# A change to a kernel

A Trainium2 kernel in raw Bass. Each change is traced through the code before it is run; then its result is given, and at the end why.

## The inputs

The reference program's inputs, by name, type and shape:

~~~text
L0_attn_x: float32 [4, 256, 256]
L0_attn_q_w: float32 [256, 256]
L0_attn_kv_w: float32 [128, 256]
L0_attn_c_w: float32 [256, 256]
L0_ffn_router_weight: float32 [8, 256]
L0_ffn_gate_up_proj: float32 [8, 352, 256]
L0_ffn_down_proj: float32 [8, 256, 176]
L0_ffn_sh_gate_w: float32 [704, 256]
L0_ffn_sh_up_w: float32 [704, 256]
L0_ffn_sh_down_w: float32 [256, 704]
L0_ffn_shared_gate_w: float32 [1, 256]
L0_c: float32 [4, 256]
L0_wmod: float32 [256, 1536]
L1_attn_Wq: float32 [256, 256]
L1_attn_Wk: float32 [256, 256]
L1_attn_Wv: float32 [256, 256]
L1_attn_Wo: float32 [256, 256]
L1_ffn_expert_wealth: float32 [8]
L1_ffn_conf_W: float32 [8, 256]
L1_ffn_conf_b: float32 [8]
L1_ffn_base_gate: float32 [256, 896]
L1_ffn_base_up: float32 [256, 896]
L1_ffn_base_down: float32 [896, 256]
L1_ffn_gate_A: float32 [8, 256, 64]
L1_ffn_gate_B: float32 [8, 64, 896]
L1_ffn_up_A: float32 [8, 256, 64]
L1_ffn_up_B: float32 [8, 64, 896]
L1_ffn_down_A: float32 [8, 896, 64]
L1_ffn_down_B: float32 [8, 64, 256]
L1_c: float32 [4, 256]
L1_wmod: float32 [256, 1536]
~~~

## The kernel

This version passes the check below. Parts that the changes do not touch are left out, as marked.

~~~python
from contextlib import ExitStack
import numpy as np
import concourse.bass as bass
from concourse import mybir
F32, BF16, U32 = mybir.dt.float32, mybir.dt.bfloat16, mybir.dt.uint32
ACT = mybir.ActivationFunctionType
ALU = mybir.AluOpType
AX = mybir.AxisListType.X
P = 128
B, S, D = 4, 256, 256
TB = S // P
DC = D // P
NH, HD = 16, 16
NKV = [4, 16]
QK = [(NH + n) * HD for n in NKV]
QKV = [(NH + 2 * n) * HD for n in NKV]
NPART = 6
E = 8
I0, ISH = 176, 704
H0 = E * I0 + ISH
HC0 = -(-H0 // P)
HP0 = (HC0 + 1) // 2
I1, R1 = 896, 64
IC1 = I1 // P
RC1 = E * R1 // P
EPS = 1e-5
SCALE = HD ** -0.5
LORA = 16.0 / 64.0
NEG = -1e30
ATT, FFN = 0, 1
def rows0(i):
    return min(P, H0 - i * P)
def chunks_of(p):
    return [i for i in (2 * p, 2 * p + 1) if i < HC0]
def plan():
    jobs = []
    state = {"ring": list(range(8)), "at": 0}
    def job(kind, *key, n=1, banks=None):
        if banks is None:
            banks = []
            for _ in range(n):
                banks.append(state["ring"][state["at"] % len(state["ring"])])
                state["at"] += 1
        jobs.append((kind, key, banks))
    def ring(banks):
        state["ring"], state["at"] = banks, 0
    def prepare(L, b):
        job("xT", L, ATT, b)
        for j in range(TB):
            for i in range(-(-QKV[L] // 512)):
                job("qkv", L, b, j, i)
        for j in range(TB):
            for i in range(2):
                job("stq", L, b, j, i)
            for i in range(-(-NKV[L] // 8)):
                job("stk", L, b, j, i)
        for i in range(NH // 4):
            job("mx0", L, b, i)
        for i in range(NH // 2):
            job("mx1", L, b, i)
        job("mT", L, b)
    def early(L, half, b):
        job("xT", L, half, b)
        if half == FFN:
            job("rt", L, b)
    def attend(L, b, others):
        units = NH // 2
        for u in range(units + 1):
            if u < units:
                job("T", L, b, u, banks=[2 * (u % 2), 2 * (u % 2) + 1])
            for _ in range(-(-len(others) // (units + 1 - u))):
                jobs.append(others.pop(0))
            if u > 0:
                job("pv", L, b, u - 1, banks=[4 + (u - 1) // 2 % 2])
        job("op", L, b)
    def aside(f, *a):
        n = len(jobs)
        f(*a)
        out = jobs[n:]
        del jobs[n:]
        return out
    for L in range(2):
        for i in range(3):
            job("mod", L, i)
        job("mt", L)
        if L == 0:
            for b in range(B):
                job("gb", L, b)
    for L in range(2):
        ring([6, 7])
        prepare(L, 0)
        for b in range(B):
            attend(L, b, aside(prepare, L, b + 1) if b < B - 1 else [])
        ring(list(range(8)))
        if L == 0:
            early(L, FFN, 0)
            for b in range(B):
                for p in range(3):
                    job("g", b, p)
                    job("u", b, p)
                job("wT", L, b)
                for p in range(HP0):
                    job("wb", b, p)
                    if p + 3 < HP0:
                        job("g", b, p + 3)
                        job("u", b, p + 3)
                    if p == 5 and b < B - 1:
                        early(L, FFN, b + 1)
                job("dn", L, b)
            for b in range(B):
                job("gb", 1, b)
        else:
            early(L, FFN, 0)
            for b in range(B):
                for i in range(IC1):
                    job("base", b, i)
                job("wT", L, b)
                for k in range(2):
                    for q in range(RC1 // 2):
                        job("sel", b, k, q)
                job("wk", b)
                for c in range(RC1):
                    job("xa", b, c)
                for k in range(2):
                    for i in range(IC1):
                        job("lora", b, k, i)
                    if k == 0 and b < B - 1:
                        early(L, FFN, b + 1)
                    if k == 1:
                        for q in range(RC1 // 2):
                            job("da", b, 0, q)
                for q in range(RC1 // 2):
                    job("da", b, 1, q)
                job("dn", L, b)
    return jobs
INPUTS = [
    ("x", (P, B * TB, D), F32), ("cT", (P, 2, DC, B), F32), ("wmod", (P, 2, DC, 6 * D), F32),
    ("wqkv0", (P, DC, QKV[0]), F32), ("wo0", (P, DC, D), F32),
    ("wqkv1", (P, DC, QKV[1]), F32), ("wo1", (P, DC, D), F32),
    ("wr0", (P, DC, E + 1), F32), ("wr1", (P, DC, E), F32), ("bw", (P, 2, E), F32),
    ("wgu0", (P, DC, 2, H0), F32), ("wd0", (P, HC0, D), F32),
    ("wa1", (P, DC, 2, E * R1), F32), ("wbase1", (P, DC, 2, I1), F32),
    ("wb1", (P, RC1, 2, I1), F32), ("wda1", (P, IC1, E * R1), F32),
    ("wd1", (P, IC1, D), F32), ("wdb1", (P, RC1, D), F32),
    ("identf", (P, P), F32), ("rope", (P, 2, TB, 2, HD), F32),
# ... lines 146 to 150 left out
def build(nc, dram, out):
    jobs = plan()
    order = {}
    nth = {}
    owner, before = {}, {}
    seen = {}
    for n, (kind, key, banks) in enumerate(jobs):
        group = key[:2] + (key[2] // 2,) if kind == "pv" else None
        order[kind, key] = n
        count_as = ("pv", group) if kind == "pv" else (kind, key)
        if count_as not in nth:
            nth[count_as] = seen.get(kind, 0)
            seen[kind] = seen.get(kind, 0) + 1
        before[n] = {owner[k] for k in banks if k in owner and owner[k] != count_as}
        for k in banks:
            owner[k] = count_as
    with ExitStack() as ctx:
        def sb(name, shape, dt):
            return ctx.enter_context(nc.sbuf_tensor(name, shape, dt))
        def sem(name):
            return ctx.enter_context(nc.semaphore(name))
# ... lines 172 to 201 left out
        wT = sb("w_partsT", [3 * (E + 1), 2, S], BF16)
        WB = DC * 2 * H0 + HC0 * D
        wreg = sb("expert_weights", [P, WB], F32)
        def carve(region, at, shape, dt=F32):
            n = int(np.prod(shape))
            words = n * (2 if dt == BF16 else 4) // 4
            v = region[:, at:at + words]
            if dt != F32:
                v = v.bitcast(dt)
            names = "abcde"[:len(shape)]
            if len(shape) > 1:
                v = v.rearrange(f"p ({' '.join(names)}) -> p {' '.join(names)}",
                                **dict(zip(names, shape)))
            return v, at + words
        wgu0, at = carve(wreg, 0, (DC, 2, H0))
        wd0, _ = carve(wreg, at, (HC0, D))
        wbase1, at = carve(wreg, 0, (DC, 2, I1))
        wa1, at = carve(wreg, at, (DC, 2, E * R1))
        wb1, at = carve(wreg, at, (RC1, 2, I1))
# ... lines 221 to 224 left out
        wdb1, _ = carve(areg, 0, (RC1, D))
        AR = 24576
        arena = sb("arena", [P, AR], F32)
        vpad, at = carve(arena, 0, (2, TB, NH, P))
        qk_at = at
        qT, at = carve(arena, at, (2, NH, S), BF16)
        kT, at = carve(arena, at, (2, NH, S), BF16)
        pr, at = carve(arena, at, (2, 3 * S))
        qs_at = at
        qs, at = carve(arena, at, (2, 2 * NH, NPART, HD), BF16)
        qkr, at = carve(arena, at, (2, 2 * NH, HD))
        rot, at = carve(arena, at, (2 * NH, HD))
        rot2, at = carve(arena, at, (2 * NH, HD))
        aT, at = carve(arena, at, (2, DC, S))
        rs, at = carve(arena, at, (S,))
        assert at <= AR
        mx = sb("row_max", [P, 2, TB, NH], F32)
        mrest = sb("max_rest", [P, TB, NH], F32)
        mparts = sb("max_parts", [P, 2, TB, 3, NH], BF16)
        mT = sb("max_T", [3 * NH, 2, S], BF16)
        wmod, at = carve(arena, qk_at, (2, DC, 6 * D))
        modr, at = carve(arena, qs_at, (2, 6 * D))
        hid0, at = carve(arena, qk_at, (HC0, S))
        s0, at = carve(arena, at, (2, 2, S))
        xam, at = carve(arena, 0, (2, RC1, 2, S))
        base, at = carve(arena, at, (IC1, 2, S))
        hk, at = carve(arena, at, (2, IC1, S))
        hw, at = carve(arena, at, (IC1, S))
        selb, at = carve(arena, at, (2, RC1, S), BF16)
        wkb, at = carve(arena, at, (2, S))
        gu1, at = carve(arena, at, (2, 2, S))
        sl1, at = carve(arena, at, (2, S))
        hm, at = carve(arena, at, (2, S))
        tk, at = carve(arena, at, (RC1, S))
        tk1, at = carve(arena, at, (2, 2, S))
        wda1, at = carve(arena, at, (IC1, E * R1))
        wd1, at = carve(arena, at, (IC1, D))
        assert at <= AR, at
        pt = ctx.enter_context(nc.psum_tensor("psum", [P, 8, 512], F32))
        ptb = pt[:, :, :].bitcast(BF16)
        pe_jobs = sem("pe_jobs")
        done = {k: sem("done_" + k) for k in seen}
# ... lines 267 to 281 left out
        h_ready = sem("h_ready")
        hw_ready = sem("hw_ready")
        tsum_ready, tprod_ready = sem("tsum_ready"), sem("tprod_ready")
        out_ready, stored = sem("out_ready"), sem("stored")
        dve_step, act_step, pool_step = sem("dve_step"), sem("act_step"), sem("pool_step")
        def after_pe(eng, kind, key):
            eng.wait_ge(pe_jobs, order[kind, key] + 1)
        def after(eng, kind, key):
            eng.wait_ge(done[kind], nth[kind, key] + 1)
        def need(eng, *names):
            for n in names:
                eng.wait_ge(loaded[n], 16)
        def chain(eng, s):
            count = [0]
            def link(ins):
                count[0] += 1
                ins.then_inc(s, 1)
                eng.wait_ge(s, count[0])
            return link
        def step_of(L, half, b):
            return (2 * L + half) * B + b
        def tok(L, b, j):
            return (L * B + b) * TB + j
        def unit(L, b, u):
            return (L * B + b) * (NH // 2) + u
        def p_slot(b, p):
            return (b * HP0 + p) % 2
        block = ctx.enter_context(nc.Block())
        @block.sync
        def _(sp):
            def load(name, dst):
                sp.dma_start(dst, dram[name]).then_inc(loaded[name], 16)
            def load_small(name):
                t = small[name]
                load(name, t[tuple(slice(None) for _ in t.shape)])
            load_small("cT")
            load("wmod", wmod)
            sp.dma_start(x[:, :, :], dram["x"]).then_inc(loaded["x"], 16)
            for name in ("identf", "wqkv0", "rope", "identb", "maskQ0", "maskQ1", "msel",
                         "maskT", "wo0", "wr0", "iota", "wsel0"):
                load_small(name)
            load("wgu0", wgu0)
            load("wd0", wd0)
            for name in ("wqkv1", "wo1", "wr1", "bw", "wsel1"):
                load_small(name)
            after_pe(sp, "dn", (0, B - 1))
            load("wdb1", wdb1)
            load("wbase1", wbase1)
            load("wa1", wa1)
            load("wb1", wb1)
            after(sp, "op", (1, B - 1))
            load("wda1", wda1)
            load("wd1", wd1)
            for b in range(B):
                sp.wait_ge(out_ready, b + 1)
                sp.dma_start(out.rearrange("b (j p) d -> p (b j) d", p=P)[:, b * TB:(b + 1) * TB, :],
                             x[:, b * TB:(b + 1) * TB, :]).then_inc(stored, 16)
            sp.wait_ge(stored, 16 * B)
        @block.tensor
        def _(pe):
            mm = nc.tensor.matmul
            for n, (kind, key, banks) in enumerate(jobs):
                for k, kk in sorted(before[n]):
                    pe.wait_ge(done[k], nth[k, kk] + 1)
                pb = pt[:, banks[0], :]
                if kind == "mod":
                    L, i = key
                    if i == 0:
                        pe.wait_ge(silu_ready, L + 1)
                        need(pe, "wmod")
                    for c in range(DC):
                        last = mm(pb[0:B, :], scT[:, L, c, :], wmod[:, L, c, i * 512:(i + 1) * 512],
                                  start=c == 0, stop=c == DC - 1)
                elif kind == "mt":
                    L, = key
                    need(pe, "identf")
                    after(pe, "mod", (L, 2))
                    for q, col in enumerate((0, 128, 256, 384, 768, 896, 1024, 1152)):
                        last = nc.tensor.transpose(pb[:, q * B:(q + 1) * B], modr[0:B, L, col:col + P],
                                                   small["identf"][0:B, 0:B])
                elif kind == "gb":
                    L, b = key
                    need(pe, "identf")
                    pe.wait_ge(gates_ready, L + 1)
                    last = mm(pb, small["identf"][0:B, b:b + 1].broadcast_to((B, P)),
                              gate4[:, L, :, :].rearrange("p g d -> p (g d)"), start=True, stop=True)
                elif kind == "xT":
# ... lines 369 to 500 left out
                                  wT[0:3 * (E + 1), b % 2, :], start=True, stop=True)
                elif kind == "dn":
                    L, b = key
                    if L == 0:
                        need(pe, "wd0")
                        after(pe, "wb", (b, HP0 - 1))
                        terms = [(hid0[0:rows0(i), i, :], wd0[0:rows0(i), i, :]) for i in range(HC0)]
                    else:
                        need(pe, "wd1", "wdb1")
                        pe.wait_ge(hw_ready, (b + 1) * IC1)
                        pe.wait_ge(tsum_ready, (b + 1) * (RC1 // 2))
                        terms = [(hw[:, i, :], wd1[:, i, :]) for i in range(IC1)]
                        terms += [(tk[:, c, :], wdb1[:, c, :]) for c in range(RC1)]
                    for j in range(TB):
# ... lines 515 to 554 left out
                elif kind == "da":
                    b, k, q = key
                    need(pe, "wda1")
                    pe.wait_ge(h_ready, (2 * b + k + 1) * IC1)
                    for i2 in range(2):
                        c2 = 2 * q + i2
                        for i in range(IC1):
                            last = mm(pb[:, i2 * S:(i2 + 1) * S], wda1[:, i, c2 * P:(c2 + 1) * P],
                                      hk[:, k, i, :], start=i == 0, stop=i == IC1 - 1)
                last.then_inc(pe_jobs, 1)
        @block.scalar
        def _(act):
            need(act, "cT")
            for L in range(2):
                nc.scalar.activation(scT[:, L, :, :], small["cT"][:, L, :, :], ACT.Silu).then_inc(silu_ready, 1)
            for kind, key, banks in jobs:
                pb = pt[:, banks[0], :]
                def copy_out(dst, src, kind=kind, key=key):
                    nc.scalar.activation(dst, src, ACT.Copy).then_inc(done[kind], 1)
                if kind == "gb":
                    L, b = key
                    after_pe(act, kind, key)
                    if L == 1:
                        after(act, "dn", (0, b))
                    copy_out(gate[:, b, :, :], pb.rearrange("p (g d) -> p g d", g=2))
                elif kind == "xT":
# ... lines 581 to 592 left out
                    for c in range(DC):
                        ins = nc.scalar.activation(hT[:, st % 2, c, :], pb[:, c * S:(c + 1) * S], ACT.Identity,
                                                   bias=modT[:, L, 4 * half + c, b:b + 1],
                                                   scale=modT[:, L, 4 * half + 2 + c, b:b + 1])
                    ins.then_inc(done[kind], 1)
                elif kind == "qkv":
                    L, b, j, i = key
# ... lines 600 to 609 left out
                    for n, (which, lo, hi) in enumerate(todo):
# ... lines 611 to 616 left out
                        else:
# ... lines 618 to 630 left out
                            ins = nc.scalar.activation(dst, src, ACT.Copy)
                    ins.then_inc(done[kind], 1)
                elif kind == "stq":
                    L, b, j, i = key
# ... lines 635 to 645 left out
                elif kind == "T":
# ... lines 647 to 652 left out
                    src = pt[:, banks[0]:banks[0] + 2, :].rearrange("p b n -> p (b n)")[:, 0:3 * S]
                    nc.scalar.activation(pr[:, n % 2, :], src, ACT.Exp, scale=SCALE).then_inc(done[kind], 1)
                elif kind == "rt":
                    L, b = key
# ... lines 657 to 671 left out
                elif kind == "g":
# ... lines 673 to 679 left out
                    nc.scalar.activation(s0[0:nr, p_slot(b, p), 0:m, :],
                                         pb[0:nr, 0:m * S].rearrange("p (q s) -> p q s", q=m),
                                         ACT.Silu).then_inc(done[kind], 1)
                elif kind == "base":
                    b, i = key
# ... lines 685 to 694 left out
                elif kind == "wk":
                    b, = key
                    after_pe(act, kind, key)
                    if b > 0:
                        act.wait_ge(tsum_ready, b * (RC1 // 2))
                        act.wait_ge(hw_ready, b * IC1)
                    copy_out(wkb[:, :, :], pb.rearrange("p (g s) -> p g s", g=2))
                elif kind == "lora":
# ... lines 703 to 709 left out
        def _(dve):
            link = chain(dve, dve_step)
            vec = nc.vector
            def layer_stats(st):
                b = st % B
                if st:
                    dve.wait_ge(stats_ready, st)
                for j in range(TB):
                    ins = vec.bn_stats(stats[:, j, :], x[:, b * TB + j, :])
                link(ins)
                for j in range(TB):
                    ins = vec.bn_aggr(mv[:, st % 8, j, :], stats[:, j, :])
                ins.then_inc(stats_ready, 1)
            def residual(kind, L, half, b, banks):
                after_pe(dve, kind, (L, b))
                after(dve, "gb", (L, b))
                vec.tensor_tensor(tmp[:, :, :], pt[:, banks[0], :].rearrange("p (j d) -> p j d", j=TB),
                                  gate[:, b, half, :].unsqueeze(1).broadcast_to((P, TB, D)),
                                  ALU.mult).then_inc(done[kind], 1)
                after(dve, kind, (L, b))
                xb = x[:, b * TB:(b + 1) * TB, :]
# ... lines 731 to 736 left out
            def bf16_parts(src, rest, dst):
                link(vec.tensor_copy(dst(0), src))
                link(vec.tensor_tensor(rest, src, dst(0), ALU.subtract))
                link(vec.tensor_copy(dst(1), rest))
                return vec.tensor_tensor(dst(2), rest, dst(1), ALU.subtract)
            need(dve, "x")
            for b in range(B):
                layer_stats(b)
            for kind, key, banks in jobs:
                pb = pt[:, banks[0], :]
                if kind == "mod":
                    L, i = key
                    after_pe(dve, kind, key)
                    vec.tensor_copy(modr[0:B, L, i * 512:(i + 1) * 512], pb[0:B, :]).then_inc(done[kind], 1)
                    if i == 2:
                        after(dve, kind, key)
                        g = modr[0:B, L, :].rearrange("p (g k d) -> p g k d", g=2, k=3)[:, :, 2, :]
                        a, s = tmp[0:B, :, :], gate4[:, L, :, :]
                        link(vec.scalar_tensor_tensor(a, g, -1.0, g, ALU.mult, ALU.max))
                        vec.tensor_scalar(s, g, 0.0, 2.0, ALU.is_ge, ALU.mult)
                        link(vec.tensor_scalar(a, a, 0.25, None, ALU.max))
                        vec.scalar_tensor_tensor(s, s, -1.0, a, ALU.add, ALU.mult).then_inc(gates_ready, 1)
                elif kind == "mt":
                    L, = key
                    after_pe(dve, kind, key)
                    link(vec.tensor_copy(modT[:, L, :, :], pb[:, 0:8 * B].rearrange("p (q b) -> p q b", q=8)))
                    m = modT[:, L, :, :].rearrange("p (g k c) b -> p g k (c b)", g=2, k=2)[:, :, 1, :]
                    vec.tensor_scalar(m, m, 1.0, None, ALU.add).then_inc(done[kind], 1)
                elif kind == "xT":
                    L, half, b = key
                    st = step_of(*key)
                    dve.wait_ge(rstd_ready, st + 1)
                    if st >= 2:
                        q = st - 2
                        after_pe(dve, "xT", (q // (2 * B), q // B % 2, q % B))
                    for j in range(TB):
                        ins = vec.tensor_scalar(xn[:, st % 2, j, :], x[:, b * TB + j, :],
                                                mv[:, st % 8, j, 0:1], rstd[:, st % 8, j:j + 1],
                                                ALU.subtract, ALU.mult)
                    ins.then_inc(xn_ready, 1)
                elif kind == "qkv":
                    L, b, j, i = key
                    if i < -(-QKV[L] // 512) - 1:
                        continue
                    t = tok(L, b, j)
                    nh = NH + NKV[L]
                    need(dve, "rope")
                    after(dve, kind, key)
                    r = qkr[:, t % 2, 0:nh, :]
                    o, o2 = rot[:, 0:nh, :], rot2[:, 0:nh, :]
                    cs = small["rope"][:, L, j, 0, :].unsqueeze(1).broadcast_to((P, nh, HD))
                    sn = small["rope"][:, L, j, 1, :].unsqueeze(1).broadcast_to((P, nh, HD))
                    hh = HD // 2
                    if t:
# ... lines 791 to 807 left out
                elif kind == "stk":
# ... lines 809 to 813 left out
                    vec.tensor_copy(kT[0:NPART * HD, b % 2, 8 * i:8 * i + n, j * P:(j + 1) * P],
                                    ptb[0:NPART * HD, banks[0], 0:n * P].rearrange("p (h q) -> p h q", h=n))\
                       .then_inc(done[kind], 1)
                elif kind in ("mx0", "mx1"):
                    L, b, i = key
                    j = 0 if kind == "mx0" else 1
                    nh = 512 // (P * (j + 1))
                    after_pe(dve, kind, key)
                    vec.tensor_reduce(mx[:, b % 2, j, i * nh:(i + 1) * nh], pb.rearrange("p (h k) -> p h k", h=nh),
                                      AX, ALU.max).then_inc(done[kind], 1)
                elif kind == "mT":
                    L, b = key
                    after(dve, "mx1", (L, b, NH // 2 - 1))
                    if L or b:
                        dve.wait_ge(max_ready, L * B + b)
                    bf16_parts(mx[:, b % 2, :, :], mrest[:, :, :],
                               lambda s: mparts[:, b % 2, :, s, :]).then_inc(max_ready, 1)
                elif kind == "pv":
# ... lines 832 to 836 left out
                    if L or b or g:
                        dve.wait_ge(done[kind], nth[kind, (L, b, g)])
                    if b >= 2 and g == 0:
                        after_pe(dve, "op", (L, b - 2))
                    link(vec.reciprocal(rs[0:P // 2, :], pb[P // 2:P, 0:S]))
                    lo = P // 2 * (g % 2)
                    vec.tensor_tensor(aT[lo:lo + P // 2, b % 2, g // 2, :], pb[0:P // 2, 0:S],
                                      rs[0:P // 2, :], ALU.mult).then_inc(done[kind], 1)
                elif kind == "op":
                    residual(kind, key[0], ATT, key[1], banks)
                elif kind == "rt":
# ... lines 848 to 853 left out
                    if L == 0:
                        vec.tensor_copy(lg[:, :, :], src).then_inc(done[kind], 1)
                        after(dve, kind, key)
                        vals = lg
                    else:
                        need(dve, "bw")
                        vec.tensor_tensor(lg[:, :, 0:E], src,
                                          small["bw"][:, 0:1, :].broadcast_to((P, TB, E)),
                                          ALU.add).then_inc(done[kind], 1)
                        after(dve, kind, key)
                        vec.tensor_copy(comb2[:, :, 0:E], lg[:, :, 0:E]).then_inc(z_ready, 1)
# ... lines 865 to 890 left out
                            vec.tensor_scalar(comb[:, j, 0:E], small["iota"][:, :], topf[:, j, 0:1],
                                              sig[:, j, 0:1], ALU.is_equal, ALU.mult)
                            ins = vec.tensor_scalar(comb2[:, j, 0:E], small["iota"][:, :], topf[:, j, 1:2],
                                                    sig[:, j, 1:2], ALU.is_equal, ALU.mult)
# ... lines 895 to 902 left out
                                vec.tensor_scalar(cp1[:, b % 2, j, k * E:(k + 1) * E], small["iota"][:, :],
                                                  topf[:, j, k:k + 1], None, ALU.is_equal)
                        bf16_parts(sig[:, :, 0:2], wres[:, :, 0:2],
                                   lambda s: cp1[:, b % 2, :, 2 * E + 2 * s:2 * E + 2 * s + 2])\
                            .then_inc(wparts_ready, 1)
                elif kind == "u":
                    b, p = key
                    after(dve, "g", (b, p))
                    after_pe(dve, kind, key)
                    if b > 0 and p == 0:
                        after_pe(dve, "dn", (0, b - 1))
                    i0, m = 2 * p, len(chunks_of(p))
                    nr = rows0(i0 + m - 1)
                    vec.tensor_tensor(hid0[0:nr, i0:i0 + m, :], s0[0:nr, p_slot(b, p), 0:m, :],
                                      pb[0:nr, 0:m * S].rearrange("p (q s) -> p q s", q=m),
                                      ALU.mult).then_inc(done[kind], 1)
                elif kind == "wb":
                    b, p = key
                    after_pe(dve, kind, key)
                    after(dve, "u", (b, p))
                    i0, m = 2 * p, len(chunks_of(p))
                    nr = rows0(i0 + m - 1)
                    h = hid0[0:nr, i0:i0 + m, :]
                    vec.tensor_tensor(h, h, pb[0:nr, 0:m * S].rearrange("p (q s) -> p q s", q=m),
                                      ALU.mult).then_inc(done[kind], 1)
                elif kind == "dn":
                    residual(kind, key[0], FFN, key[1], banks)
                elif kind == "xa":
                    b, c = key
# ... lines 932 to 936 left out
                    for k in range(2):
                        ins = vec.tensor_tensor(xam[:, k, c, :, :], pb.rearrange("p (g s) -> p g s", g=2),
                                                selb[:, k, c:c + 1, :].broadcast_to((P, 2, S)), ALU.mult)
                    ins.then_inc(done[kind], 1)
                elif kind == "lora":
                    b, k, i = key
# ... lines 943 to 948 left out
                    vec.tensor_tensor(g, pb.rearrange("p (g s) -> p g s", g=2), base[:, i, :, :],
                                      ALU.add).then_inc(done[kind], 1)
                    after(dve, kind, key)
                    dve.wait_ge(silu1, n + 1)
                    vec.tensor_tensor(hk[:, k, i, :], sl1[:, n % 2, :], g[:, 1, :], ALU.mult).then_inc(h_ready, 1)
                elif kind == "da":
# ... lines 955 to 959 left out
                    vec.tensor_tensor(tk1[:, n % 2, :, :], pb.rearrange("p (g s) -> p g s", g=2),
                                      selb[:, k, 2 * q:2 * q + 2, :], ALU.mult).then_inc(done[kind], 1)
        @block.gpsimd
        def _(pool):
# ... lines 964 to 967 left out
            def inverse_std(st):
                pool.wait_ge(stats_ready, st + 1)
                link(gp.tensor_scalar(ve[:, st % 8, :], mv[:, st % 8, :, 1], EPS, None, ALU.add))
                gp.tensor_tensor(rstd[:, st % 8, :], ve[:, st % 8, :], mhalf[:, :], ALU.pow).then_inc(rstd_ready, 1)
# ... lines 972 to 975 left out
            for r in range(2 * TB):
                v = vpad[:, r // TB, r % TB, :, :]
                ones = bass.AP(v.tensor, v.offset + P // 2, [v.ap[0], [4 * P, NH // 4], [P + HD, 4], [1, HD]])
                ins = gp.memset(ones, 1.0)
            ins.then_inc(vpad_ready, 1)
            for kind, key, banks in jobs:
                if kind == "qkv":
                    L, b, j, i = key
                    if i < -(-QKV[L] // 512) - 1:
                        continue
                    t = tok(L, b, j)
                    nh = NH + NKV[L]
                    pool.wait_ge(parts_ready, t + 1)
                    s = qs[:, t % 2, :, :, :]
                    q4 = s[:, 0:NH, :, :].rearrange("p h (a c) d -> p h a c d", c=2)
                    gp.tensor_copy(q4[:, :, 1:3, 0, :], q4[:, :, 0:1, 0, :].broadcast_to((P, NH, 2, HD)))
# ... lines 992 to 1024 left out
def constants():
# ... lines 1026 to 1033 left out
    rope = np.zeros((2, S, 2, HD), np.float32)
    for L, f in enumerate((f0, f1)):
# ... lines 1036 to 1052 left out
    c["wsel0"] = np.tile(w, (3, 1)).reshape(3 * (E + 1), HC0, P).astype(bf)
# ... lines 1054 to 1061 left out
def layouts(a):
    def kmajor(w):
        return w.reshape(w.shape[0] // P, P, *w.shape[1:]).transpose(1, 0, *range(2, w.ndim + 1))
    def halves(w):
        return w.reshape(-1, HD // 2, 2, D).transpose(0, 2, 1, 3).reshape(-1, D)
    o = {}
    o["x"] = a["L0_attn_x"].reshape(B * TB, P, D).transpose(1, 0, 2)
    o["cT"] = np.stack([kmajor(a[f"L{L}_c"].T) for L in range(2)], 1)
    o["wmod"] = np.stack([kmajor(a[f"L{L}_wmod"]) for L in range(2)], 1)
    kv = a["L0_attn_kv_w"]
    half = kv.shape[0] // 2
    o["wqkv0"] = kmajor(np.concatenate([halves(a["L0_attn_q_w"]), halves(kv[:half]), kv[half:]], 0).T)
    o["wo0"] = kmajor(a["L0_attn_c_w"].T)
    o["wqkv1"] = kmajor(np.concatenate([a["L1_attn_Wq"], a["L1_attn_Wk"], a["L1_attn_Wv"]], 0).T)
    o["wo1"] = kmajor(a["L1_attn_Wo"].T)
    o["wr0"] = kmajor(np.concatenate([a["L0_ffn_router_weight"], a["L0_ffn_shared_gate_w"]], 0).T)
# ... lines 1078 to 1093 left out
def kernel(**inputs):
# ... lines 1095 to 1100 left out
    for name, shape, dt in INPUTS:
# ... lines 1102 to 1104 left out
        dram[name] = nc.dram_tensor("in_" + name, list(shape), dt, kind="ExternalInput").ap()
    out = nc.dram_tensor("out_x", [B, S, D], F32, kind="ExternalOutput").ap()
# ... lines 1107 to 1110 left out
~~~

## The check

Each version is built for the chip and then run in the instruction-level simulator with its race detector on. The run must end, and the outputs must be finite and agree with the reference within bounds. A version can fail by a data race, a semaphore race, a deadlock, NaN or inf, wrong values, a read of memory that it has not written, or a refusal by the build. The simulator fills memory that was never written with NaN and refuses most reads of bytes that still belong to an earlier tile.

## Change 1, to the kernel above

~~~diff
--- before.py
+++ after.py
@@ -44,97 +44,161 @@
         jobs.append((kind, key, banks))
     def ring(banks):
         state["ring"], state["at"] = banks, 0
-    def prepare(L, b):
-        job("xT", L, ATT, b)
+    def norm(L, half, b):
+        job("ln", L, half, b, banks=[])
+    def qkv(L, b):
         for j in range(TB):
             for i in range(-(-QKV[L] // 512)):
                 job("qkv", L, b, j, i)
-        for j in range(TB):
-            for i in range(2):
-                job("stq", L, b, j, i)
-            for i in range(-(-NKV[L] // 8)):
-                job("stk", L, b, j, i)
-        for i in range(NH // 4):
-            job("mx0", L, b, i)
-        for i in range(NH // 2):
-            job("mx1", L, b, i)
-        job("mT", L, b)
-    def early(L, half, b):
-        job("xT", L, half, b)
-        if half == FFN:
-            job("rt", L, b)
-    def attend(L, b, others):
+    def stack(L, b, j):
+        for i in range(2):
+            job("stq", L, b, j, i)
+        for i in range(-(-NKV[L] // 8)):
+            job("stk", L, b, j, i)
+    def maxima(L, b, part):
+        for i in range(part * 4, part * 4 + 4):
+            if i < NH // 4:
+                job("mx0", L, b, i)
+            else:
+                job("mx1", L, b, i - NH // 4)
+        if part == 2:
+            job("mp", L, b, banks=[])
+    def attend(L, b):
+        nb = b + 1
         units = NH // 2
         for u in range(units + 1):
             if u < units:
                 job("T", L, b, u, banks=[2 * (u % 2), 2 * (u % 2) + 1])
-            for _ in range(-(-len(others) // (units + 1 - u))):
-                jobs.append(others.pop(0))
+            if nb < B:
+                if u in (0, 1):
+                    job("rope", L, nb, u, banks=[])
+                if u in (3, 4):
+                    stack(L, nb, u - 3)
+                if u in (5, 6, 7):
+                    maxima(L, nb, u - 5)
+                if b + 2 < B:
+                    if u == 2:
+                        norm(L, ATT, b + 2)
+                    if u == 5:
+                        job("xT", L, ATT, b + 2)
+            else:
+                if u == 1:
+                    norm(L, FFN, 0)
+                if u == 3:
+                    job("xT", L, FFN, 0)
+                if u == 5:
+                    job("rt", L, 0)
             if u > 0:
                 job("pv", L, b, u - 1, banks=[4 + (u - 1) // 2 % 2])
+        if b + 2 < B:
+            qkv(L, b + 2)
+        elif b == B - 1 and L == 0:
+            job("wT", L, 0)
         job("op", L, b)
-    def aside(f, *a):
-        n = len(jobs)
-        f(*a)
-        out = jobs[n:]
-        del jobs[n:]
-        return out
+        if nb < B:
+            job("mT", L, nb)
+    for i in range(3):
+        job("mod", 0, i)
+    job("mt", 0)
     for L in range(2):
-        for i in range(3):
-            job("mod", L, i)
-        job("mt", L)
+        ring(list(range(8)))
         if L == 0:
+            norm(L, ATT, 0)
+            job("xT", L, ATT, 0)
+            qkv(L, 0)
+            for j in range(TB):
+                job("rope", L, 0, j, banks=[])
             for b in range(B):
                 job("gb", L, b)
-    for L in range(2):
+            norm(L, ATT, 1)
+            job("xT", L, ATT, 1)
+            for i in range(3):
+                job("mod", 1, i)
+            job("mt", 1)
+        for j in range(TB):
+            stack(L, 0, j)
+        qkv(L, 1)
+        for part in range(3):
+            maxima(L, 0, part)
+        job("mT", L, 0)
         ring([6, 7])
-        prepare(L, 0)
         for b in range(B):
-            attend(L, b, aside(prepare, L, b + 1) if b < B - 1 else [])
+            attend(L, b)
         ring(list(range(8)))
         if L == 0:
-            early(L, FFN, 0)
+            ahead = 3
             for b in range(B):
-                for p in range(3):
-                    job("g", b, p)
-                    job("u", b, p)
-                job("wT", L, b)
+                if b == 0:
+                    for p in range(ahead):
+                        job("g", b, p)
+                        job("u", b, p)
                 for p in range(HP0):
                     job("wb", b, p)
-                    if p + 3 < HP0:
-                        job("g", b, p + 3)
-                        job("u", b, p + 3)
-                    if p == 5 and b < B - 1:
-                        early(L, FFN, b + 1)
+                    if p + ahead < HP0:
+                        job("g", b, p + ahead)
+                        job("u", b, p + ahead)
+                    if p == 1 and b < B - 1:
+                        norm(L, FFN, b + 1)
+                    if p == 2 and b < B - 1:
+                        job("xT", L, FFN, b + 1)
+                    if p == 3 and b < B - 1:
+                        job("rt", L, b + 1)
+                    if b == B - 1:
+                        if p == 0:
+                            norm(1, ATT, 0)
+                        if p == 1:
+                            job("xT", 1, ATT, 0)
+                        if p == 2:
+                            qkv(1, 0)
+                        if p in (3, 4):
+                            job("rope", 1, 0, p - 3, banks=[])
+                        if p == 4:
+                            norm(1, ATT, 1)
+                        if p == 5:
+                            job("xT", 1, ATT, 1)
+                if b < B - 1:
+                    job("wT", L, b + 1)
+                    for p in range(ahead):
+                        job("g", b + 1, p)
+                        job("u", b + 1, p)
                 job("dn", L, b)
             for b in range(B):
                 job("gb", 1, b)
         else:
-            early(L, FFN, 0)
-            for b in range(B):
-                for i in range(IC1):
+            def inputs(b):
+                for i in range(3):
                     job("base", b, i)
                 job("wT", L, b)
                 for k in range(2):
                     for q in range(RC1 // 2):
                         job("sel", b, k, q)
-                job("wk", b)
+                job("base", b, 3)
                 for c in range(RC1):
                     job("xa", b, c)
+                for i in range(4, IC1):
+                    job("base", b, i)
+                job("wk", b)
+            inputs(0)
+            for b in range(B):
                 for k in range(2):
                     for i in range(IC1):
                         job("lora", b, k, i)
-                    if k == 0 and b < B - 1:
-                        early(L, FFN, b + 1)
-                    if k == 1:
-                        for q in range(RC1 // 2):
-                            job("da", b, 0, q)
-                for q in range(RC1 // 2):
-                    job("da", b, 1, q)
+                        if k == 0 and b < B - 1:
+                            if i == 1:
+                                norm(L, FFN, b + 1)
+                            if i == 3:
+                                job("xT", L, FFN, b + 1)
+                            if i == 5:
+                                job("rt", L, b + 1)
+                for k in range(2):
+                    for q in range(RC1 // 2):
+                        job("da", b, k, q)
+                if b < B - 1:
+                    inputs(b + 1)
                 job("dn", L, b)
     return jobs
 INPUTS = [
-    ("x", (P, B * TB, D), F32), ("cT", (P, 2, DC, B), F32), ("wmod", (P, 2, DC, 6 * D), F32),
+    ("x", (P, B * TB, D), F32), ("cT", (P, 2, DC, B), F32), ("wmod0", (P, DC, 6 * D), F32), ("wmod1", (P, DC, 6 * D), F32),
     ("wqkv0", (P, DC, QKV[0]), F32), ("wo0", (P, DC, D), F32),
     ("wqkv1", (P, DC, QKV[1]), F32), ("wo1", (P, DC, D), F32),
     ("wr0", (P, DC, E + 1), F32), ("wr1", (P, DC, E), F32), ("bw", (P, 2, E), F32),
@@ -154,9 +218,13 @@
     nth = {}
     owner, before = {}, {}
     seen = {}
+    finished = 0
     for n, (kind, key, banks) in enumerate(jobs):
+        if not banks:
+            continue
         group = key[:2] + (key[2] // 2,) if kind == "pv" else None
-        order[kind, key] = n
+        finished += 1
+        order[kind, key] = finished
         count_as = ("pv", group) if kind == "pv" else (kind, key)
         if count_as not in nth:
             nth[count_as] = seen.get(kind, 0)
@@ -229,8 +297,8 @@
         qk_at = at
         qT, at = carve(arena, at, (2, NH, S), BF16)
         kT, at = carve(arena, at, (2, NH, S), BF16)
+        pr_at = at
         pr, at = carve(arena, at, (2, 3 * S))
-        qs_at = at
         qs, at = carve(arena, at, (2, 2 * NH, NPART, HD), BF16)
         qkr, at = carve(arena, at, (2, 2 * NH, HD))
         rot, at = carve(arena, at, (2 * NH, HD))
@@ -243,8 +311,8 @@
         mparts = sb("max_parts", [P, 2, TB, 3, NH], BF16)
         mT = sb("max_T", [3 * NH, 2, S], BF16)
         wmod, at = carve(arena, qk_at, (2, DC, 6 * D))
-        modr, at = carve(arena, qs_at, (2, 6 * D))
-        hid0, at = carve(arena, qk_at, (HC0, S))
+        modr = [carve(arena, w, (6 * D,))[0] for w in (at, pr_at)]
+        hid0, at = carve(arena, qk_at, (2, HC0, S))
         s0, at = carve(arena, at, (2, 2, S))
         xam, at = carve(arena, 0, (2, RC1, 2, S))
         base, at = carve(arena, at, (IC1, 2, S))
@@ -285,7 +353,7 @@
         out_ready, stored = sem("out_ready"), sem("stored")
         dve_step, act_step, pool_step = sem("dve_step"), sem("act_step"), sem("pool_step")
         def after_pe(eng, kind, key):
-            eng.wait_ge(pe_jobs, order[kind, key] + 1)
+            eng.wait_ge(pe_jobs, order[kind, key])
         def after(eng, kind, key):
             eng.wait_ge(done[kind], nth[kind, key] + 1)
         def need(eng, *names):
@@ -315,10 +383,12 @@
                 t = small[name]
                 load(name, t[tuple(slice(None) for _ in t.shape)])
             load_small("cT")
-            load("wmod", wmod)
+            load("wmod0", wmod[:, 0, :, :])
             sp.dma_start(x[:, :, :], dram["x"]).then_inc(loaded["x"], 16)
-            for name in ("identf", "wqkv0", "rope", "identb", "maskQ0", "maskQ1", "msel",
-                         "maskT", "wo0", "wr0", "iota", "wsel0"):
+            for name in ("identf", "wqkv0", "rope", "identb"):
+                load_small(name)
+            load("wmod1", wmod[:, 1, :, :])
+            for name in ("maskQ0", "maskQ1", "msel", "maskT", "wo0", "wr0", "iota", "wsel0"):
                 load_small(name)
             load("wgu0", wgu0)
             load("wd0", wd0)
@@ -341,6 +411,8 @@
         def _(pe):
             mm = nc.tensor.matmul
             for n, (kind, key, banks) in enumerate(jobs):
+                if not banks:
+                    continue
                 for k, kk in sorted(before[n]):
                     pe.wait_ge(done[k], nth[k, kk] + 1)
                 pb = pt[:, banks[0], :]
@@ -348,7 +420,7 @@
                     L, i = key
                     if i == 0:
                         pe.wait_ge(silu_ready, L + 1)
-                        need(pe, "wmod")
+                        need(pe, f"wmod{L}")
                     for c in range(DC):
                         last = mm(pb[0:B, :], scT[:, L, c, :], wmod[:, L, c, i * 512:(i + 1) * 512],
                                   start=c == 0, stop=c == DC - 1)
@@ -357,7 +429,7 @@
                     need(pe, "identf")
                     after(pe, "mod", (L, 2))
                     for q, col in enumerate((0, 128, 256, 384, 768, 896, 1024, 1152)):
-                        last = nc.tensor.transpose(pb[:, q * B:(q + 1) * B], modr[0:B, L, col:col + P],
+                        last = nc.tensor.transpose(pb[:, q * B:(q + 1) * B], modr[L][0:B, col:col + P],
                                                    small["identf"][0:B, 0:B])
                 elif kind == "gb":
                     L, b = key
@@ -504,7 +576,7 @@
                     if L == 0:
                         need(pe, "wd0")
                         after(pe, "wb", (b, HP0 - 1))
-                        terms = [(hid0[0:rows0(i), i, :], wd0[0:rows0(i), i, :]) for i in range(HC0)]
+                        terms = [(hid0[0:rows0(i), b % 2, i, :], wd0[0:rows0(i), i, :]) for i in range(HC0)]
                     else:
                         need(pe, "wd1", "wdb1")
                         pe.wait_ge(hw_ready, (b + 1) * IC1)
@@ -568,7 +640,7 @@
             for L in range(2):
                 nc.scalar.activation(scT[:, L, :, :], small["cT"][:, L, :, :], ACT.Silu).then_inc(silu_ready, 1)
             for kind, key, banks in jobs:
-                pb = pt[:, banks[0], :]
+                pb = pt[:, banks[0], :] if banks else None
                 def copy_out(dst, src, kind=kind, key=key):
                     nc.scalar.activation(dst, src, ACT.Copy).then_inc(done[kind], 1)
                 if kind == "gb":
@@ -743,14 +815,14 @@
             for b in range(B):
                 layer_stats(b)
             for kind, key, banks in jobs:
-                pb = pt[:, banks[0], :]
+                pb = pt[:, banks[0], :] if banks else None
                 if kind == "mod":
                     L, i = key
                     after_pe(dve, kind, key)
-                    vec.tensor_copy(modr[0:B, L, i * 512:(i + 1) * 512], pb[0:B, :]).then_inc(done[kind], 1)
+                    vec.tensor_copy(modr[L][0:B, i * 512:(i + 1) * 512], pb[0:B, :]).then_inc(done[kind], 1)
                     if i == 2:
                         after(dve, kind, key)
-                        g = modr[0:B, L, :].rearrange("p (g k d) -> p g k d", g=2, k=3)[:, :, 2, :]
+                        g = modr[L][0:B, :].rearrange("p (g k d) -> p g k d", g=2, k=3)[:, :, 2, :]
                         a, s = tmp[0:B, :, :], gate4[:, L, :, :]
                         link(vec.scalar_tensor_tensor(a, g, -1.0, g, ALU.mult, ALU.max))
                         vec.tensor_scalar(s, g, 0.0, 2.0, ALU.is_ge, ALU.mult)
@@ -762,7 +834,7 @@
                     link(vec.tensor_copy(modT[:, L, :, :], pb[:, 0:8 * B].rearrange("p (q b) -> p q b", q=8)))
                     m = modT[:, L, :, :].rearrange("p (g k c) b -> p g k (c b)", g=2, k=2)[:, :, 1, :]
                     vec.tensor_scalar(m, m, 1.0, None, ALU.add).then_inc(done[kind], 1)
-                elif kind == "xT":
+                elif kind == "ln":
                     L, half, b = key
                     st = step_of(*key)
                     dve.wait_ge(rstd_ready, st + 1)
@@ -774,14 +846,12 @@
                                                 mv[:, st % 8, j, 0:1], rstd[:, st % 8, j:j + 1],
                                                 ALU.subtract, ALU.mult)
                     ins.then_inc(xn_ready, 1)
-                elif kind == "qkv":
-                    L, b, j, i = key
-                    if i < -(-QKV[L] // 512) - 1:
-                        continue
+                elif kind == "rope":
+                    L, b, j = key
                     t = tok(L, b, j)
                     nh = NH + NKV[L]
                     need(dve, "rope")
-                    after(dve, kind, key)
+                    after(dve, "qkv", (L, b, j, -(-QKV[L] // 512) - 1))
                     r = qkr[:, t % 2, 0:nh, :]
                     o, o2 = rot[:, 0:nh, :], rot2[:, 0:nh, :]
                     cs = small["rope"][:, L, j, 0, :].unsqueeze(1).broadcast_to((P, nh, HD))
@@ -821,7 +891,7 @@
                     after_pe(dve, kind, key)
                     vec.tensor_reduce(mx[:, b % 2, j, i * nh:(i + 1) * nh], pb.rearrange("p (h k) -> p h k", h=nh),
                                       AX, ALU.max).then_inc(done[kind], 1)
-                elif kind == "mT":
+                elif kind == "mp":
                     L, b = key
                     after(dve, "mx1", (L, b, NH // 2 - 1))
                     if L or b:
@@ -909,11 +979,11 @@
                     b, p = key
                     after(dve, "g", (b, p))
                     after_pe(dve, kind, key)
-                    if b > 0 and p == 0:
-                        after_pe(dve, "dn", (0, b - 1))
+                    if b > 1 and p == 0:
+                        after_pe(dve, "dn", (0, b - 2))
                     i0, m = 2 * p, len(chunks_of(p))
                     nr = rows0(i0 + m - 1)
-                    vec.tensor_tensor(hid0[0:nr, i0:i0 + m, :], s0[0:nr, p_slot(b, p), 0:m, :],
+                    vec.tensor_tensor(hid0[0:nr, b % 2, i0:i0 + m, :], s0[0:nr, p_slot(b, p), 0:m, :],
                                       pb[0:nr, 0:m * S].rearrange("p (q s) -> p q s", q=m),
                                       ALU.mult).then_inc(done[kind], 1)
                 elif kind == "wb":
@@ -922,7 +992,7 @@
                     after(dve, "u", (b, p))
                     i0, m = 2 * p, len(chunks_of(p))
                     nr = rows0(i0 + m - 1)
-                    h = hid0[0:nr, i0:i0 + m, :]
+                    h = hid0[0:nr, b % 2, i0:i0 + m, :]
                     vec.tensor_tensor(h, h, pb[0:nr, 0:m * S].rearrange("p (q s) -> p q s", q=m),
                                       ALU.mult).then_inc(done[kind], 1)
                 elif kind == "dn":
@@ -979,10 +1049,8 @@
                 ins = gp.memset(ones, 1.0)
             ins.then_inc(vpad_ready, 1)
             for kind, key, banks in jobs:
-                if kind == "qkv":
-                    L, b, j, i = key
-                    if i < -(-QKV[L] // 512) - 1:
-                        continue
+                if kind == "rope":
+                    L, b, j = key
                     t = tok(L, b, j)
                     nh = NH + NKV[L]
                     pool.wait_ge(parts_ready, t + 1)
@@ -1067,7 +1135,8 @@
     o = {}
     o["x"] = a["L0_attn_x"].reshape(B * TB, P, D).transpose(1, 0, 2)
     o["cT"] = np.stack([kmajor(a[f"L{L}_c"].T) for L in range(2)], 1)
-    o["wmod"] = np.stack([kmajor(a[f"L{L}_wmod"]) for L in range(2)], 1)
+    for L in range(2):
+        o[f"wmod{L}"] = kmajor(a[f"L{L}_wmod"])
     kv = a["L0_attn_kv_w"]
     half = kv.shape[0] // 2
     o["wqkv0"] = kmajor(np.concatenate([halves(a["L0_attn_q_w"]), halves(kv[:half]), kv[half:]], 0).T)
~~~

### Trace

1. The diff, hunk by hunk.
 - `plan()`: new bank-less jobs `ln`, `rope`, `mp`; preparation is split, `xT`/`qkv` run up to two batches ahead, layer-1 `mod`/`mt` move after `xT(0,ATT,1)`, layer-0 `g`/`u` and layer-1 `inputs` move before `dn`.
 - `INPUTS`: `wmod` becomes `wmod0`, `wmod1`, with matching loads and `need`.
 - `build`: bank-less jobs get no `order` or `nth`; `order` is now 1-based and `after_pe` drops its `+ 1`.
 - Arena: `pr_at`; `modr` becomes two carves; `hid0` gets two slots, so `s0` moves.
 - PE skips empty `banks`; ACT and DVE set `pb = None` for them.
 - DVE: `xT` body under `ln`, `qkv` body under `rope`, `mT` body under `mp`; `u` waits for `dn` of `b - 2`. Pool: `qkv` body under `rope`.
 - `layouts`: two `wmod` arrays.

2. Counting. Formerly job n had `order = n` and a wait for n+1. Now the first PE job has `order = 1` and the wait is for 1; `last.then_inc(pe_jobs, 1)` runs only for jobs with banks. `finished` is raised under the same condition. The counts agree. `done` is built from `seen`, so the three new kinds have no semaphore; their bodies increment `xn_ready`, `max_ready` and the rope semaphores instead.

3. Arena words. `vpad` 0..8192, `qT` ..12288, `kT` ..16384, `pr` ..17920, `qs` ..20992, `qkr` ..22016, `rot`/`rot2` ..23040, `aT` ..24064, `rs` ..24320. `wmod` is 8192..14336, half each layer. `modr[0]` is 14336..15872 and `modr[1]` 16384..17920, exactly `pr`. H0 = 2112, HC0 = 17, HP0 = 9. `hid0` is 2*17*256 = 8704 words, 8192..16896; `s0` takes 1024, to 17920, which is where `qs` starts. The later carves restart at 0, so their end is unchanged, 24064. The arena size of 24576 is unchanged too.

4. Can early attention work of layer 0 destroy `wmod` or `modr`? Before `mod(1,*)` come `qkv(0,0)`, both ropes, `gb`, and `xT(0,ATT,1)`. They touch `vpad`, `qkr`, `rot` and `qs`, all outside 8192..17920. The first `qT`/`kT` writes follow `stq`/`stk` PE jobs, placed after `mt(1)`. PE matmuls complete in program order (the Trainium skill, "TensorE: Matmul & The Clock Gate"), so `wmod` and `modr` reads by PE are over. DVE also reads `modr[1]` for the gates; ACT's first `pr` write is `T(0,0,0)`, whose operands come through the later `stk`, `mx` and `mp` work of DVE. Closed.

5. Loads. `wmod1` goes to 11264..14336 with no wait, while PE may read 8192..11264: disjoint. `need(pe, f"wmod{L}")` stands at `i == 0` of each layer. Shapes are (P, 2, 1536) on both sides. `carve(..., (6*D,))` yields a two-dimensional view, on which `modr[L][0:B, ...]` is valid. Where `loaded` and `small` are built is left out, so whether `small` would allot the two new names cannot be settled from the lines.

6. `xn` and `hT` slots. `ln` at step st waits for `rstd_ready` st+1 and PE `xT` of st-2. Plan order of steps: 0, 1, then 2 and 3 inside `attend(0)` and `attend(1)`, 4 inside `attend(3)`, 5..7 at p = 1,2 of b = 0..2, 8 and 9 in b = 3, then 10 onwards. The sequence is monotone, so the semaphore values match.
 For `hT`: `xT` 2 takes slot 0 after `qkv(0,0)`; step 4 takes slot 0 after `qkv(0,2)`. Step 8 replaces step 6, whose last `g`/`u` came at b=2, p=5. Step 9 replaces step 7: at b = 3, p = 5 the plan emits `wb`, `g(3,8)`, `u(3,8)`, and only then `xT(1,ATT,1)`. ACT writes only after that PE job, so the last slot-1 reader is finished.

7. Are statistics available for the earlier `ln` jobs? `norm(0,FFN,0)` needs `op(0,0)`, issued at the end of `attend(0)`. `norm(1,ATT,0)` at b=3, p=0 needs `dn(0,0)`, and `norm(1,ATT,1)` at p=4 needs `dn(0,1)`; both are earlier. `mv[st % 8]`: step 8 overwrites slot 0, read by `ln` 0 long before. Pool's calls to `inverse_std` are partly left out.

8. Rope order. `t` runs 0,1; 2,3 in `attend(0)`; up to 7 in `attend(2)`; 8,9 in the last layer-0 FFN batch; 10 onwards later. Each `rope` waits by `after(dve, "qkv", (L, b, j, last))` on an earlier job. At t=2 `qs` slot 0 was used by `stack(0,0,0)`, already issued. `qkv(L, b+2)` rewrites `qkr`, whose users `rope(L,b+1,*)` stand at u=0,1 of the same `attend`. ACT's reuse wait is left out, but its old target, two tokens back, precedes it.

9. `vpad`: `qkv(L,b+2)` writes slot b%2. It follows the whole unit loop, hence `pv(L,b,7)`. Layer 1's `qkv(1,0)` comes during FFN, with `hid0` starting at 8192, past `vpad`. No overlap.

10. Maxima. Part 0 gives four `mx0`, parts 1 and 2 give `mx1` 0..7, then `mp`: `after(dve, "mx1", (L,b,7))` is satisfied in DVE order. `mT(L,nb)` is after T of b, so writing `mT` slot nb%2 meets only readers of b-1. `mparts` of nb-2 was read by a PE job older than `mx1(nb)`. `max_ready` still rises once per batch.

11. FFN of layer 0. At b=0, `u` writes slot 0 (8192..12544) after `T`/`pv` on PE; `g` writes `s0` over `pr` after `pv`. At b=1, slot 1 is 12544..16896, dead attention space. At b=2, `after_pe(dve, "dn", (0, 0))` guards slot 0; at b=3, `dn(0,1)` guards slot 1. `wb` and `dn` both index `b % 2`. `g(b+1,0)` has n = 9(b+1), continuing the `s0` parity. `rope(1,0)` in b=3 uses words from 17920 up, the first word past `s0`.

12. Back to attention: `stack(1,0,*)` is after `dn(0,3)`, and `after_pe` on it implies every `hid0` read by PE. DVE's last `s0` and `hid0` accesses come no later than `wb(3,8)`, which `dn` waited for. `T` writes `pr` later still.

13. `wT(0,0)` is in `attend(3)` after `rt(0,0)` at u=5. `wT(b+1)` fills the other slot, last read by `wb(b-1)`. The weight overlay of `wreg` still waits for PE `dn(0,3)`, after every layer-0 `g`, `u` and `dn`.

14. Layer 1 FFN. `inputs(b+1)` follows all `da(b)`, so `selb`, `base`, `xam` readers are earlier jobs. `wk(b+1)` in ACT waits for `tsum_ready` 2(b+1) and `hw_ready` 7(b+1). Do these depend on `dn(b)`, which now comes later? Both come from `lora(b)` and `da(b)` work; PE waits for them before `dn`, not the reverse. `lora(b+1)` is after `dn(b)`, so `hw` and `tk` reuse finds an earlier PE job. The `base` index stays 0,1,2,3,4,5,6, and the `da` order is unchanged.

15. Banks and cycles. `before` names only earlier owners, with the ring on 6 and 7 in attention, T on 0..3, pv on 4,5. Bank-less jobs do not shift ownership. Each wait printed on a job points to an earlier job in the common list or to an earlier step of the same job, so all engines walking it in order meet no cycle.

16. Forecast. No fault follows from the printed lines. The riskiest access is `hid0[:, 1]` and `s0` over `kT`/`pr` while layer-1 ropes run beside them. It is closed by `s0` ending at 17920 = start of `qs`, by `after_pe(dve, "dn", (0, b - 2))`, and by `stack(1,0)` following `dn(0,3)`. The remaining doubt is in left-out waits and in the allocation list for the new input names. A pass is the likelier result.

Verdict before the run: it passes the check (chance of passing: 77 in 100).

### Result

The version passed the check.

## Why change 1 passed

A near version failed with a data race:

~~~text
RaceCondition: Single-core race (core 0)
WRITE(arena) without proper synchronization with prior op READ(arena) which is Pool instruction #25, but this WRITE is only synchronized with Pool instructions through #19.
Prior Instruction I-7655 :  PL TensorCopy out=[dt.bfloat16@arena_set+38960:[[49152, 128], [96, 16], [1, 16]]] in=[dt.bfloat16@arena_set+38928:[[49152, 128], [96, 16], [1, 16]]] 
Current Instruction I-5660 : DVE TensorCopy wait:S[pe_jobs]>=13 out=[dt.float32@arena_set+19456:[[24576, 4], [1, 512]]] in=[dt.float32@psum_set:[[4096, 4], [1, 512]]]  update:S[done_mod]++1
~~~

From that version to this one:

~~~diff
--- before.py
+++ after.py
@@ -298,6 +298,6 @@
         qT, at = carve(arena, at, (2, NH, S), BF16)
         kT, at = carve(arena, at, (2, NH, S), BF16)
+        pr_at = at
         pr, at = carve(arena, at, (2, 3 * S))
-        qs_at = at
         qs, at = carve(arena, at, (2, 2 * NH, NPART, HD), BF16)
         qkr, at = carve(arena, at, (2, 2 * NH, HD))
@@ -312,5 +312,5 @@
         mT = sb("max_T", [3 * NH, 2, S], BF16)
         wmod, at = carve(arena, qk_at, (2, DC, 6 * D))
-        modr, at = carve(arena, qs_at, (2, 6 * D))
+        modr = [carve(arena, w, (6 * D,))[0] for w in (at, pr_at)]
         hid0, at = carve(arena, qk_at, (2, HC0, S))
         s0, at = carve(arena, at, (2, 2, S))
@@ -430,5 +430,5 @@
                     after(pe, "mod", (L, 2))
                     for q, col in enumerate((0, 128, 256, 384, 768, 896, 1024, 1152)):
-                        last = nc.tensor.transpose(pb[:, q * B:(q + 1) * B], modr[0:B, L, col:col + P],
+                        last = nc.tensor.transpose(pb[:, q * B:(q + 1) * B], modr[L][0:B, col:col + P],
                                                    small["identf"][0:B, 0:B])
                 elif kind == "gb":
@@ -820,8 +820,8 @@
                     L, i = key
                     after_pe(dve, kind, key)
-                    vec.tensor_copy(modr[0:B, L, i * 512:(i + 1) * 512], pb[0:B, :]).then_inc(done[kind], 1)
+                    vec.tensor_copy(modr[L][0:B, i * 512:(i + 1) * 512], pb[0:B, :]).then_inc(done[kind], 1)
                     if i == 2:
                         after(dve, kind, key)
-                        g = modr[0:B, L, :].rearrange("p (g k d) -> p g k d", g=2, k=3)[:, :, 2, :]
+                        g = modr[L][0:B, :].rearrange("p (g k d) -> p g k d", g=2, k=3)[:, :, 2, :]
                         a, s = tmp[0:B, :, :], gate4[:, L, :, :]
                         link(vec.scalar_tensor_tensor(a, g, -1.0, g, ALU.mult, ALU.max))
~~~

The easiest place to break was the scratch for layer 1's modulation. The plan now puts `mod(1,*)` after `rope(0,0,j)`, while Pool may still be expanding `qs` and the DVE copy waits only on its own PE job. That job is number 13: three `mod`, `mt`, `xT`, two `qkv`, four `gb`, `xT`, then `mod(1,0)`.

`modr = [carve(arena, w, (6 * D,))[0] for w in (at, pr_at)]` keeps it right. `modr[1]` takes words 16384 to 17920, the bytes of `pr`, which ACT first writes at `T(0,0,0)`, after `mt(1)`. `modr[0]` takes 14336 to 15872, inside `kT`, whose first writes also come later.

The near version carved both at `qs_at`, 17920. Layer 1 began at 19456, exactly `qs` slot 1. The message shows the DVE write at 19456 waiting for `pe_jobs>=13`, and a Pool TensorCopy reading from bf16 element 38928, word 19464, that is, inside that slot. The write was ordered only with Pool through #19, and the read is #25. The rule comes from the message: a write must be synchronized with a prior read of the same bytes. Neither that PE job nor anything that PE waited for before it follows Pool's `qs` copies, so it does not order them.

The trace in hindsight. Step 4 decided it: it asked what runs before `mod(1,*)` and found `vpad`, `qkr`, `rot` and `qs` all outside 8192 to 17920. The near run confirms that this is the line that matters. Step 16 named `hid0[:, 1]` and `s0` as the riskiest access instead; its bound also recounts, 16896 + 1024 = 17920, the start of `qs`.

Steps 4, 7 and 8 leaned partly on left-out waits and Pool lines, and step 5 left the allocation of `wmod0` and `wmod1` open. The pass settles these for the simulator; a chip run is not run.

To carry over. When a job is moved ahead in the plan and its scratch shares an arena, list every engine still reading or writing those words at the new place, and check that the waits ahead of the write cover each of them; a wait on a PE job need not order Pool's copies.
